# Cross-attention layers and MLP in split float32, two batch halves

A Trainium2 kernel in raw Bass, and a series of changes to it. Each change is traced through the code, then its result is given.

The program runs the batch in two halves of `HB = 4` items: a first cross-attention with 32 heads of 16, two more attention layers with 16 heads of 128, then an MLP in four groups. Float32 matmul operands are kept as a rounded `hi` part and a residual `lo` part, and `three` sums three matmul products of them in PSUM. The sync engine loads weights and tokens through the two slots of `raw`, and Pool splits them; the context goes through two `ctx_raw` buffers and is split by Scalar (`ctx_hi`) and Vector (`ctx_lo`). The Tensor engine fills the rotating PSUM tensors `pj`, `scores` and `tp` and the single `o_ps`, which Scalar and Vector evacuate. Counting semaphores order everything; their targets are running totals with one fixed increment per half, such as `PJ_H` or `RAW_H // 2`.

## The inputs

The reference program's inputs, by name, type and shape:

~~~text
x: float32 [8, 112, 512]
ctx_2048: float32 [8, 375, 512]
mask_Bx1xSxS2_ff0: float32 [8, 1, 112, 375]
L0_xattn_Wq: float32 [512, 512]
L0_xattn_bq: float32 [512]
L0_xattn_Wk: float32 [512, 128]
L0_xattn_bk: float32 [128]
L0_xattn_Wv: float32 [512, 128]
L0_xattn_bv: float32 [128]
L0_xattn_Wo: float32 [512, 512]
L0_xattn_bo: float32 [512]
L0_xattn_gamma: float32 [512]
L0_xattn_beta: float32 [512]
L1_xattn_ln1_scale: float32 [512]
L1_xattn_ln1_offset: float32 [512]
L1_xattn_wq1: float32 [512, 2048]
L1_xattn_bq1: float32 [2048]
L1_xattn_wk1: float32 [512, 2048]
L1_xattn_bk1: float32 [2048]
L1_xattn_wv1: float32 [512, 2048]
L1_xattn_bv1: float32 [2048]
L1_xattn_wo1: float32 [2048, 512]
L1_xattn_bo1: float32 [512]
L1_xattn_bias_k1: float32 [1, 1, 16, 128]
L1_xattn_bias_v1: float32 [1, 1, 16, 128]
L1_xattn_ln2_scale: float32 [512]
L1_xattn_ln2_offset: float32 [512]
L1_xattn_wq2: float32 [512, 2048]
L1_xattn_bq2: float32 [2048]
L1_xattn_wk2: float32 [512, 2048]
L1_xattn_bk2: float32 [2048]
L1_xattn_wv2: float32 [512, 2048]
L1_xattn_bv2: float32 [2048]
L1_xattn_wo2: float32 [2048, 512]
L1_xattn_bo2: float32 [512]
L1_xattn_bias_k2: float32 [1, 1, 16, 128]
L1_xattn_bias_v2: float32 [1, 1, 16, 128]
L1_xattn_ln_mlp_scale: float32 [512]
L1_xattn_ln_mlp_offset: float32 [512]
L1_xattn_w_fc1: float32 [512, 2048]
L1_xattn_b_fc1: float32 [2048]
L1_xattn_w_fc2: float32 [2048, 512]
L1_xattn_b_fc2: float32 [512]
~~~

## The kernel

This version passes the check below. Parts that the changes do not touch are left out, as marked.

~~~python
from contextlib import ExitStack
import concourse.bass as bass
from concourse import mybir
F32 = mybir.dt.float32
F32R = mybir.dt.float32r
ALU = mybir.AluOpType
ACT = mybir.ActivationFunctionType
AX_X = mybir.AxisListType.X
P = 128
B, L, S, D = 8, 112, 375, 512
HALVES = 2
HB = B // HALVES
T = HB * L
DC = D // P
SC = 3
KC = S // SC
SK = S + 1
NH0, HD0 = 32, 16
C0 = 4
HPC = NH0 // C0
KV2 = 2
ATT = 2
NH1, HD1 = 16, 128
G1 = 4
HPG = NH1 // G1
GW = HPG * HD1
MLPG = 4
# ... lines 28 to 30 left out
PJ, SCR, TP = 3, 2, 2
PJ_P = HB * SC
PJ_C = PJ_P + 12
PJ_CU = 15
PJ_W0 = PJ_C + C0 * PJ_CU
PJ_A = PJ_W0 + 6
PJ_GU = HPG + HB * (HPG + SC) + HB
PJ_AU = 6 + G1 * PJ_GU
PJ_M = PJ_A + ATT * PJ_AU
PJ_MU = 9
PJ_H = PJ_M + 6 + MLPG * PJ_MU
MID_P = HB * SC
MID_C = MID_P + 2 + HPC // 2
MID_CU = 9
MID_A = MID_C + C0 * MID_CU
MID_GU = HPG + HB * (HPG + SC)
MID_AU = HB + G1 * MID_GU
MID_M = MID_A + ATT * MID_AU
MID_H = MID_M + HB + MLPG * HPG
CH_KEYS = {1: 0, 2: 1, 3: 3, 4: 4}
CH_Q, CH_PLACED = 2, 5
PR_Q, PR_KEYS, PR_PLACED = 0, 1, 2
SC_CU, SC_GU = HB * HPC, HB * HPG
SC_A = C0 * SC_CU + 4
SC_H = SC_A + ATT * G1 * SC_GU
TP_CU = HB * HPC + 2 * HB + HB
TP_A = C0 * TP_CU
TP_H = TP_A + ATT * G1 * SC_GU
TM_CU = TP_CU - 2 * HB
TM_A = C0 * TM_CU
TM_H = TM_A + ATT * G1 * SC_GU
O_CU = 2 * HB
O_A = C0 * O_CU
O_H = O_A + ATT * G1 * HB
C1 = C0 + 1
WQ_H = C1 + ATT * G1 + MLPG
WK_H = C1 + ATT * G1
WV_H = 1 + ATT * G1
WO_H = 1 + ATT * G1 + MLPG
RAW_X = 2
RAW_C = RAW_X + DC
RAW_W0 = RAW_C + 2 * C1
RAW_A = RAW_W0 + DC
RAW_GU = 4 * DC
RAW_M = RAW_A + ATT * G1 * RAW_GU
RAW_H = RAW_M + MLPG * 2 * DC
assert PJ_H % PJ == 0 and PJ_A % PJ == 0 and PJ_GU % PJ == 0 and PJ_MU % PJ == 0
assert RAW_C % 2 == 0 and RAW_W0 % 2 == 0
PRM_LN = ATT * G1 * 16
PRM_B1 = PRM_LN + 3 * 8
PRM_C = PRM_B1 + 16
PRM_N = PRM_C + 2 + C0 * 3
CUR_A = 1 + 2 * C0
CUR_H = CUR_A + ATT * G1 + MLPG
CTX_H = HB * DC // 2
ST_H = (2 + ATT * G1) * HB
NL = ATT + 1
TP_ORDER = []
for n in range(HB * HPC):
    TP_ORDER.append(("probs", n))
    if n >= 9 and n % 4 == 1:
        TP_ORDER.append(("four", (n - 9) // 4))
    if n >= 14 and n % HPC == 6:
        TP_ORDER.append(("batch", (n - 14) // HPC))
TP_ORDER += [("four", 2 * HB - 2), ("four", 2 * HB - 1), ("batch", HB - 1)]
assert len(TP_ORDER) == TP_CU
def tp_unit(what, i):
    return TP_ORDER.index((what, i))
def tp_mid_unit(what, i):
    unit = tp_unit(what, i)
    return unit - sum(w == "four" for w, _ in TP_ORDER[:unit])
def xattn_program(nc, x, x_t, ctx_t, mask, wq0, wk0, wv0, wo0, wq, wk, wv, wo, w1, w2,
                  bias_v, bv, prm_in, rows_in, out):
    bv_hi_dram = nc.dram_tensor("bv_hi_scratch", (ATT * G1, GW), F32, kind="Internal").ap()
    bv_lo_dram = nc.dram_tensor("bv_lo_scratch", (ATT * G1, GW), F32, kind="Internal").ap()
    with ExitStack() as ctx:
        def sb(name, shape, dt=F32):
            return ctx.enter_context(nc.sbuf_tensor(name, shape, dt))
        def sem(name):
            return ctx.enter_context(nc.semaphore(name))
        ctx_hi = sb("ctx_hi", [P, DC, HB, SK], F32R)
        ctx_lo = sb("ctx_lo", [P, DC, HB, SK], F32R)
        h_hi = sb("h_hi", [P, DC, T], F32R)
        h_lo = sb("h_lo", [P, DC, T], F32R)
# ... lines 115 to 130 left out
        cur = sb("cur", [P, 16])
        ln_cur = sb("ln_cur", [P, 8])
        neg_max = sb("neg_max", [P, HPC])
        row_sum = sb("row_sum", [P, 2, HPC])
        inv_sum = sb("inv_sum", [P, HPC])
        stats = sb("stats", [P, HB, 6])
        mean_var = sb("mean_var", [P, HB, 2])
        std = sb("std", [P, HB])
        rstd = sb("rstd", [P, HB])
        eps = sb("eps", [P, 2])
        probs_flat = probs[:].rearrange("p h n -> p (h n)")
        tmp = [probs_flat[:, 512 * i:512 * i + 512] for i in range(3)]
        ctx_raw = [probs_flat[:, 768 * i:768 * i + 2 * S].rearrange("p (c n) -> p c n", c=2) for i in range(2)]
        xa = xacc[:].rearrange("p (b n) -> p b n", b=HB)
        mask_v = xacc[0:L, 0:HB * S].rearrange("p (b n) -> p b n", b=HB)
        q0_split = [qo_lo[:, e, :] for e in range(2)]
        place_sel = qo_lo[:].rearrange("p h n -> p (h n)")[:, 2 * T:2 * T + 2 * HPC * P].rearrange(
            "p (e j m) -> p e j m", e=2, j=HPC)
        o_t = xacc[0:32, 1536:1536 + T]
        pt0 = [[pt_hi[:], pt_lo[:]],
               [w["k"][:].rearrange("p c n -> p (c n)")[:, 512:512 + 4 * SC * L].rearrange(
                   "p (h n) -> p h n", h=4) for w in (w_hi, w_lo)]]
        k0 = [k_hi[:, 0, :], k_lo[:, 0, :]]
        v0 = [v[:].rearrange("p (n d) -> p n d", d=P) for v in (v_hi, v_lo)]
        v1 = [v[:].rearrange("p (c n) -> p c n", c=SC) for v in (v_hi, v_lo)]
# ... lines 156 to 160 left out
        pj = [ctx.enter_context(nc.psum_tensor(f"pj{i}", [P, 512], F32)) for i in range(PJ)]
        scores = [ctx.enter_context(nc.psum_tensor(f"scores{i}", [P, 512], F32)) for i in range(SCR)]
        tp = [ctx.enter_context(nc.psum_tensor(f"tp{i}", [P, 512], F32)) for i in range(TP)]
        o_ps = ctx.enter_context(nc.psum_tensor("o_ps", [P, 512], F32))
        pj_ready, pj_mid, pj_free = sem("pj_ready"), sem("pj_mid"), sem("pj_free")
        sc_ready = sem("sc_ready")
        tp_ready, tp_mid, tp_free = sem("tp_ready"), sem("tp_mid"), sem("tp_free")
        o_ready, o_mid, o_free = sem("o_ready"), sem("o_mid"), sem("o_free")
        max_ready, exp_ready = sem("max_ready"), sem("exp_ready")
        inv_ready, norm_ready = sem("inv_ready"), sem("norm_ready")
        raw_ready = [sem("raw_ready0"), sem("raw_ready1")]
        raw_free = [sem("raw_free0"), sem("raw_free1")]
        split_hi = sem("split_hi")
        w_ready = {n: sem(f"w{n}_ready") for n in "qkvo"}
        w_free = {n: sem(f"w{n}_free") for n in "qkvo"}
        tok_ready, ctx_ready = sem("tok_ready"), sem("ctx_ready")
        ctx_in, ctx_hi_ready, half_begun = [sem("ctx_in0"), sem("ctx_in1")], sem("ctx_hi_ready"), sem("half_begun")
        cur_ready, sel_zero, sel_ready = sem("cur_ready"), sem("sel_zero"), sem("sel_ready")
        v0c_ready, kbias_hi = sem("v0c_ready"), sem("kbias_hi")
        o_inv, o_nat_ready = sem("o_inv"), sem("o_nat_ready")
        qh_done = sem("qh_done")
        ln_chain, std_ready, xn_ready, ln_t, ln_par = (
            sem("ln_chain"), sem("std_ready"), sem("xn_ready"), sem("ln_t"), sem("ln_par"))
        post_ln, bias_added, stats_ready = sem("post_ln"), sem("bias_added"), sem("stats_ready")
        mask_in, x_in, rows_ready, bvrow_in, out_done = (
            sem("mask_in"), sem("x_in"), sem("rows_ready"), sem("bvrow_in"), sem("out_done"))
        setup_dma, setup_dve, setup_pool, setup_bv = (
            sem("setup_dma"), sem("setup_dve"), sem("setup_pool"), sem("setup_bv"))
        pool_passed, dve_passed, pe_passed = sem("pool_passed"), sem("dve_passed"), sem("pe_passed")
        block = ctx.enter_context(nc.Block())
        @block.sync
        def _(sp):
            sp.dma_start(prm[:], prm_in).then_inc(setup_dma, 16)
            sp.dma_start(xa[0:ATT * G1, 0, :], bias_v).then_inc(setup_dma, 16)
            sp.dma_start(xa[0:ATT * G1, 1, :], bv).then_inc(setup_dma, 16)
            def load(half_use, n, src, shape):
                slot = n % 2
                dst = raw[:, slot, 0:shape[0] * shape[1]]
                if shape[0] > 1:
                    dst = dst.rearrange("p (c n) -> p c n", c=shape[0])
                sp.wait_ge(raw_free[slot], half_use + n // 2 + 1)
                sp.dma_start(dst, src).then_inc(raw_ready[slot], 16)
            with sp.Fori(0, HALVES) as hf:
                base = hf * (RAW_H // 2)
                for i in range(2):
                    load(base, i, wv0[2 * i * P:(2 * i + 2) * P, :].rearrange(
                        "(c p) n -> p c n", p=P), (2, P))
                for i in range(CTX_H):
                    if i == 0:
                        sp.wait_ge(half_begun, hf + 1)
                    if i >= 2:
                        sp.wait_ge(ctx_ready, hf * CTX_H + i - 1)
                    sp.dma_start(ctx_raw[i % 2],
                                 ctx_t[2 * (i % 2) * P:2 * (i % 2) * P + 2 * P, bass.ds(hf * HB + i // 2, 1), :].rearrange(
                                     "(c p) b n -> p c (b n)", p=P)).then_inc(ctx_in[i % 2], 16)
                    if i in (1, 3, 5, 7):
                        c = i // 2
                        load(base, RAW_X + c, x_t[c * P:(c + 1) * P, bass.ds(hf * T, T)], (1, T))
                sp.wait_ge(out_done, hf * 16 + 16)
                sp.dma_start(mask_v, mask[bass.ds(hf * HB, HB), :, :].rearrange("b p n -> p b n")).then_inc(mask_in, 16)
                with sp.Fori(0, C1) as c:
                    cb = base + RAW_C // 2 + c
                    load(cb, 0, wq0[:, bass.ds(c * P, P)].rearrange("(c p) n -> p c n", p=P), (DC, P))
                    load(cb, 1, wk0[:, bass.ds(c * P, P)].rearrange("(c p) n -> p c n", p=P), (DC, P))
                for c in range(DC):
                    load(base, RAW_W0 + c, wo0[c * P:(c + 1) * P, :], (1, GW))
                with sp.Fori(0, ATT) as a:
                    with sp.Fori(0, G1) as g:
                        gb = base + RAW_A // 2 + (a * G1 + g) * (RAW_GU // 2)
                        for i, w in enumerate((wq, wk, wv)):
                            for c in range(DC):
                                load(gb, DC * i + c,
                                     w[bass.ds(a * D + c * P, P), bass.ds(g * GW, GW)], (1, GW))
                        for c in range(DC):
                            load(gb, 3 * DC + c,
                                 wo[bass.ds((a * G1 + g) * GW + c * P, P), :], (1, GW))
                with sp.Fori(0, MLPG) as m:
                    mb = base + RAW_M // 2 + m * DC
                    for c in range(DC):
                        load(mb, c, w1[c * P:(c + 1) * P, bass.ds(m * GW, GW)], (1, GW))
                    for c in range(DC):
                        load(mb, DC + c, w2[bass.ds(m * GW + c * P, P), :], (1, GW))
            sp.wait_ge(out_done, 16 * (HALVES + 1))
        @block.gpsimd
        def _(pool):
            nc.gpsimd.memset(ident[:], 0.0).then_inc(setup_pool, 1)
            nc.gpsimd.memset(eps[:, 0:1], EPS0)
            nc.gpsimd.memset(eps[:, 1:2], EPS1)
            nc.gpsimd.memset(ctx_hi[:, :, :, S:SK].bitcast(F32), 0.0)
            nc.gpsimd.memset(ctx_lo[:, :, :, S:SK].bitcast(F32), 0.0)
            pool.wait_ge(setup_pool, 1)
            nc.gpsimd.affine_select(out=ident[:], in_=ident[:], compare_op=ALU.not_equal, fill=1.0,
                                    base=0, pattern=[[-1, P]], channel_multiplier=1).then_inc(setup_pool, 1)
            for s in raw_free:
                pool.sem_inc(s, 1)
            def split(half_base, n, shape, hi, lo, signal, k):
                slot = n % 2
# ... lines 258 to 260 left out
                pool.wait_ge(raw_ready[slot], (half_base + (n // 2 + 1)) * 16)
                pool.sem_inc(pool_passed, 1)
                nc.gpsimd.tensor_scalar(hi, src, 1.0, 0.0, ALU.mult, ALU.add).then_inc(split_hi, 1)
                pool.wait_ge(split_hi, half_base * 2 + n + 1)
                nc.gpsimd.tensor_tensor(lo, src, hi.bitcast(F32), ALU.subtract).then_inc(signal, k)
                return slot
            def split_free(half_base, n, shape, hi, lo, signal, k, done):
                slot = split(half_base, n, shape, hi, lo, signal, k)
                pool.wait_ge(signal, done)
                pool.sem_inc(raw_free[slot], 1)
            def weights(half_base, n0, name, use, pieces=DC):
                pool.wait_ge(w_free[name], use + 1)
                for c in range(pieces):
                    if pieces == DC:
                        hi, lo, shape = w_hi[name][:, c, :], w_lo[name][:, c, :], (1, GW)
                    else:
                        wd = DC // pieces * P
                        hi, lo = (f[:, wd * c:wd * c + wd].rearrange("p (c n) -> p c n", n=P)
                                  for f in flat[name])
                        shape = (DC // pieces, P)
                    k = DC // pieces
                    split_free(half_base, n0 + c, shape, hi, lo, w_ready[name], k,
                               use * DC + k * (c + 1))
            with pool.Fori(0, HALVES) as hf:
                base = hf * (RAW_H // 2)
                pool.wait_ge(pj_free, hf * PJ_H + PJ)
                weights(base, 0, "v", hf * WV_H, pieces=2)
                for c in range(DC):
                    split_free(base, RAW_X + c, (1, T), h_hi[:, c, :], h_lo[:, c, :], tok_ready, 1,
                               hf * DC + c + 1)
                with pool.Fori(0, C1) as c:
                    weights(base + RAW_C // 2 + c, 0, "q", hf * WQ_H + c, pieces=1)
                    weights(base + RAW_C // 2 + c, 1, "k", hf * WK_H + c, pieces=1)
                weights(base, RAW_W0, "o", hf * WO_H)
                with pool.Fori(0, ATT) as a:
                    with pool.Fori(0, G1) as g:
                        gb = base + RAW_A // 2 + (a * G1 + g) * (RAW_GU // 2)
                        weights(gb, 0, "q", hf * WQ_H + C1 + a * G1 + g)
                        weights(gb, DC, "k", hf * WK_H + C1 + a * G1 + g)
                        weights(gb, 2 * DC, "v", hf * WV_H + 1 + a * G1 + g)
# ... lines 301 to 306 left out
        def _(pe):
            def three(dst, lhs, rhs, first, last):
                (l_hi, l_lo), (r_hi, r_lo) = lhs, rhs
                nc.tensor.matmul(dst, l_hi, r_hi, start=first, stop=False)
                nc.tensor.matmul(dst, l_hi, r_lo, start=False, stop=False)
                return nc.tensor.matmul(dst, l_lo, r_hi, start=False, stop=last)
            def transpose(dst, src, parts):
                return nc.tensor.transpose(dst, src, ident[0:parts, 0:parts])
# ... lines 315 to 335 left out
            def ln_stage(base, unit, nl):
                for b in range(HB):
                    pe.wait_ge(xn_ready, nl * HB + b + 1)
                    pe.wait_ge(pj_free, base + unit + b + 1)
                    for c in range(DC):
                        last = transpose(pj[(unit + b) % PJ][:, c * L:(c + 1) * L],
                                         tmp[0][0:L, c * P:(c + 1) * P], L)
                    last.then_inc(pj_ready, 3 if b == HB - 1 else 1)
            pe.wait_ge(setup_dve, 1)
            with pe.Fori(0, HALVES) as hf:
                pjb = hf * PJ_H
                for b in range(HB):
                    pe.wait_ge(ctx_ready, hf * CTX_H + 2 * (b + 1))
                    for s in range(SC):
                        unit = b * SC + s
                        pe.wait_ge(pj_free, pjb + unit + 1)
                        if unit == 0:
                            pe.wait_ge(w_ready["v"], hf * WV_H * DC + DC)
                        for c in range(DC):
                            last = three(pj[unit % PJ][0:KC, 0:P],
                                         [t[:, c, b, s * KC:(s + 1) * KC] for t in (ctx_hi, ctx_lo)],
                                         [f[:, c * P:(c + 1) * P] for f in flat["v"]],
                                         c == 0, c == DC - 1)
                        last.then_inc(pj_ready, 1)
                pe.wait_ge(tok_ready, hf * DC + DC)
                pe.sem_inc(pe_passed, 1)
                def queries0(base, unit, use, chunks):
                    if chunks[0] == 0:
                        pe.wait_ge(pj_free, base + unit + 1)
                        pe.wait_ge(w_ready["q"], use * DC + DC)
                    for c in chunks:
                        last = three(pj[unit % PJ][:, 0:T], [f[:, c * P:(c + 1) * P] for f in flat["q"]],
                                     (h_hi[:, c, :], h_lo[:, c, :]), c == 0, c == DC - 1)
                    if chunks[-1] == DC - 1:
                        last.then_inc(pj_ready, 1)
                def keys0(base, unit, use, b, chunks):
                    if chunks[0] == 0:
                        pe.wait_ge(pj_free, base + unit + 1)
                        pe.wait_ge(w_ready["k"], use * DC + DC)
                    for c in chunks:
                        last = three(pj[unit % PJ][:, 0:SK], [f[:, c * P:(c + 1) * P] for f in flat["k"]],
                                     (ctx_hi[:, c, b, :], ctx_lo[:, c, b, :]), c == 0, c == DC - 1)
                    if chunks[-1] == DC - 1:
                        last.then_inc(pj_ready, 1)
# ... lines 380 to 387 left out
                def scores0(csc, n):
                    b, j = n // HPC % HB, n % HPC
                    pe.wait_ge(max_ready, csc + n + 1)
                    nc.tensor.matmul(scores[n % SCR][0:L, 0:SK], qo_hi[:, j, b * L:(b + 1) * L],
                                     k0[b % 2], start=True, stop=True).then_inc(sc_ready, 1)
# ... lines 393 to 436 left out
                    def out_transpose0(b):
                        unit = tp_unit("batch", b)
                        pe.wait_ge(o_nat_ready, (hf * C0 + c8) * HB + b + 1)
                        pe.wait_ge(tp_free, ctp + unit + 1)
                        transpose(tp[unit % TP][:, 0:L],
                                  o_nat[0:L, :, :].rearrange("p h d -> p (h d)"), L).then_inc(tp_ready, 1)
# ... lines 443 to 559 left out
                        def out1(b):
                            pe.wait_ge(o_free, gof + b + 2)
                            out_part(gpj, hf * WO_H + ag + 1, PJ_GU - HB, b,
                                     [q[:, HPG:2 * HPG, :] for q in (qo_hi, qo_lo)])
# ... lines 564 to 573 left out
                pe.wait_ge(pj_free, pjb + PJ_M + 6 + PJ)
                pe.sem_inc(pe_passed, 1)
                with pe.Fori(0, MLPG) as m:
                    mpj = pjb + m * PJ_MU + (PJ_M + 6)
                    q_stage(mpj, hf * WQ_H + m + (C1 + ATT * G1), 0)
                    def ready2(h):
                        pe.wait_ge(pj_free, mpj + h + 1 + PJ)
# ... lines 581 to 584 left out
        def _(act):
            def move(dst, src, ready, n, bias=None, mid=None):
                act.wait_ge(ready, n)
                if bias is None:
                    i = nc.scalar.activation(dst, src, ACT.Copy)
                else:
                    i = nc.scalar.activation(dst, src, ACT.Identity, bias=bias)
                if mid is not None:
                    i.then_inc(mid, 1)
            def ln_std(nn, which):
                act.wait_ge(ln_chain, nn * 5 + 4)
                nc.scalar.activation(std[0:L, :], mean_var[0:L, :, 1], ACT.Sqrt,
                                     bias=eps[0:L, which:which + 1]).then_inc(std_ready, 1)
            def ln_stage(nl):
                for b in range(HB):
                    act.wait_ge(ln_t, (nl * HB + b + 1) * 4)
                    nc.scalar.activation(h_hi[:, :, b * L:(b + 1) * L],
                                         tmp[1][:, 0:T].rearrange("p (c l) -> p c l", c=DC),
                                         ACT.Copy).then_inc(pj_mid, 1)
            act.wait_ge(setup_bv, 3)
            act.dma_start(bv_hi_dram, pt_hi[:].rearrange("p h n -> p (h n)")[0:8, 0:GW].bitcast(F32)).then_inc(setup_dma, 16)
            act.dma_start(bv_lo_dram, pt_lo[:].rearrange("p h n -> p (h n)")[0:8, 0:GW].bitcast(F32)).then_inc(setup_dma, 16)
            act.wait_ge(setup_dma, 80)
            act.sem_inc(out_done, 16)
            act.wait_ge(setup_pool, 2)
            for s in w_free.values():
                act.sem_inc(s, 1)
            with act.Fori(0, HALVES) as hf:
                pjb = hf * PJ_H
                def split_ctx(i):
                    c = 2 * (i % 2)
                    act.wait_ge(ctx_in[i % 2], (hf * (CTX_H // 2) + i // 2 + 1) * 16)
                    nc.scalar.activation(ctx_hi[:, c:c + 2, i // 2, 0:S], ctx_raw[i % 2],
                                         ACT.Copy).then_inc(ctx_hi_ready, 1)
                for i in range(4):
                    split_ctx(i)
                for b in range(HB):
                    for s in range(SC):
                        unit = b * SC + s
                        move(v0[0][0:KC, unit, :], pj[unit % PJ][0:KC, 0:P], pj_ready, pjb + unit + 1,
                             mid=pj_mid)
                        if s < 2 and b < HB - 2:
                            split_ctx(2 * b + 4 + s)
                def queries0(base, unit):
                    act.wait_ge(pj_ready, base + unit + 1)
                    act.sem_inc(w_free["q"], 1)
                    nc.scalar.activation(q0_split[0], pj[unit % PJ][:, 0:T], ACT.Identity,
                                         bias=cur[:, 1:2]).then_inc(pj_mid, 1)
                def keys0(base, unit, b):
                    move(k0[b % 2], pj[unit % PJ][:, 0:SK], pj_ready, base + unit + 1,
                         bias=cur[:, 2:3], mid=pj_mid)
                def placed(base, unit, j):
                    move(qo_hi[:, j, :], pj[unit % PJ][:, 0:T], pj_ready, base + unit + 1, mid=pj_mid)
                def exps0(csc, n):
                    b, j, h = n // HPC, n % HPC, n % 4
                    act.wait_ge(max_ready, csc + n + 1 + SCR)
                    nc.scalar.activation(probs[0:L, h, 0:S], probs[0:L, h, 0:S], ACT.Exp,
                                         bias=neg_max[0:L, j:j + 1], scale=-1.0,
                                         accum_out=row_sum[0:L, b % 2, j:j + 1]).then_inc(exp_ready, 1)
# ... lines 644 to 654 left out
                with act.Fori(0, C0) as c8:
# ... lines 656 to 659 left out
                    def out0(b):
                        unit = tp_unit("batch", b)
                        act.wait_ge(tp_ready, ctp + unit + 1)
                        nc.scalar.activation(
                            ot0[0][:, bass.ds(c8, 1), b * L:(b + 1) * L].rearrange("p c l -> p (c l)"),
                            tp[unit % TP][:, 0:L], ACT.Identity, bias=cur[:, 0:1]).then_inc(tp_mid, 1)
                    def outputs(u):
                        move(o_t, o_ps[0:32, 0:T], o_ready, co + u + 1, mid=o_mid)
                    for n in range(SC_CU):
                        b, j, unit = n // HPC, n % HPC, tp_unit("probs", n)
                        if n >= 8 and n % 4 == 0:
                            outputs((n - 8) // 4)
                        move(pt0[n // 4 % 2][0][0:KC, n % 4, :], tp[unit % TP][0:KC, 0:SC * L], tp_ready,
                             ctp + unit + 1, mid=tp_mid)
                        exps0(csc, n + 3)
                        if j == 1:
# ... lines 676 to 678 left out
                            if b == HB - 2:
                                act.sem_inc(w_free["k"], 1)
                        if n == 15:
                            act.wait_ge(cur_ready, hf * CUR_H + 2 * c8 + 2)
# ... lines 683 to 694 left out
                act.wait_ge(exp_ready, hf * SC_H + SC_A + SCR)
                act.dma_start(xa[0:L, :, :], x[bass.ds(hf * T, T), :].rearrange("(b p) n -> p b n", p=L)).then_inc(x_in, 16)
                act.dma_start(probs_flat[0:L, :], rows_in[0:1, 0:3 * D].partition_broadcast(L)).then_inc(rows_ready, 16)
                ln_std(hf * 4, 0)
                with act.Fori(0, ATT) as a:
                    apj = pjb + a * PJ_AU + PJ_A
                    act.wait_ge(post_ln, hf * 2 * HB + 2 * HB)
                    act.dma_start(tmp[2][0:L, :], rows_in[0:1, bass.ds((a + 3) * D, D)].partition_broadcast(L)).then_inc(rows_ready, 16)
                    ln_std(hf * 4 + a + 1, 1)
                    ln_stage(hf * NL + a)
                    with act.Fori(0, G1) as g:
# ... lines 706 to 711 left out
                        def values1(b, s):
                            unit = HPG + b * (HPG + SC) + HPG + s
                            move(v1[0][0:KC, s, :], pj[unit % PJ][0:KC, :], pj_ready, gpj + unit + 1,
                                 mid=pj_mid)
                            if b == HB - 1 and s == SC - 1:
                                act.sem_inc(w_free["v"], 1)
                        def keys1(b, h):
                            unit = HPG + b * (HPG + SC) + h
                            move(k_hi[:, h, 0:S], pj[unit % PJ][:, 0:S], pj_ready, gpj + unit + 1,
                                 bias=cur[:, 4 + h:5 + h], mid=pj_mid)
                            if b == HB - 1 and h == HPG - 1:
                                act.sem_inc(w_free["k"], 1)
                        def exps1(b, h):
                            n = b * HPG + h
                            act.wait_ge(max_ready, gsc + n + 1 + SCR)
                            nc.scalar.activation(probs[0:L, h, 0:SK], scores[n % SCR][0:L, 0:SK], ACT.Exp,
                                                 bias=neg_max[0:L, h:h + 1],
                                                 accum_out=row_sum[0:L, 0, h:h + 1]).then_inc(exp_ready, 1)
                        def split_p(b, h):
                            n = b * HPG + h
                            move(pt_hi[0:KC + 1, h, :], tp[n % TP][0:KC + 1, 0:SC * L], tp_ready,
                                 gtp + n + 1, mid=tp_mid)
# ... lines 734 to 741 left out
                        act.wait_ge(o_ready, go)
                        act.dma_start(v1[0][KC:KC + 1, SC - 1, :].bitcast(F32), bv_hi_dram[bass.ds(ag, 1), :]).then_inc(bvrow_in, 16)
                        act.dma_start(v1[1][KC:KC + 1, SC - 1, :].bitcast(F32), bv_lo_dram[bass.ds(ag, 1), :]).then_inc(bvrow_in, 16)
                        for h in range(HPG):
                            if h == 2:
# ... lines 747 to 789 left out
                act.wait_ge(pj_free, pjb + PJ_H + PJ)
                act.dma_start(out[bass.ds(hf * T, T), :].rearrange("(b p) n -> p b n", p=L), xa[0:L, :, :]).then_inc(out_done, 16)
        @block.vector
        def _(dve):
            def lo_of(dst, src, hi, mid, n, signal, k=1, bias=None):
                dve.wait_ge(mid, n)
                if bias is None:
                    i = nc.vector.tensor_tensor(dst, src, hi.bitcast(F32), ALU.subtract)
                else:
                    i = nc.vector.scalar_tensor_tensor(dst, src, bias, hi.bitcast(F32), ALU.add, ALU.subtract)
                i.then_inc(signal, k)
            def ln_stat(b):
                nc.vector.bn_stats(stats[0:L, b, :], xa[0:L, b, :]).then_inc(stats_ready, 1)
# ... lines 803 to 810 left out
            def ln_stage(base, unit, nn, nl, st, mid0, par):
# ... lines 812 to 814 left out
                def normed(b):
                    nc.vector.tensor_scalar(tmp[0][0:L, :], xa[0:L, b, :], mean_var[0:L, b, 0:1],
                                            rstd[0:L, b:b + 1], ALU.subtract, ALU.mult).then_inc(xn_ready, 1)
                normed(0)
                for b in range(HB):
# ... lines 820 to 826 left out
                    if b + 1 < HB:
                        normed(b + 1)
                    lo_of(h_lo[:, :, b * L:(b + 1) * L], tmp[1][:, 0:T].rearrange("p (c l) -> p c l", c=DC),
                          h_hi[:, :, b * L:(b + 1) * L], pj_mid, mid0 + b + 1, pj_free,
                          3 if b == HB - 1 else 1)
# ... lines 832 to 835 left out
            def out_part(base, unit, b, pad=1, stat=True):
                dve.wait_ge(pj_ready, base + unit + b + 1)
                if b == HB - 1:
                    dve.sem_inc(w_free["o"], 1)
                k = pad if b == HB - 1 else 1
                nc.vector.tensor_tensor(xa[0:L, b, :], pj[(unit + b) % PJ][0:L, :], xa[0:L, b, :],
                                        ALU.add).then_inc(pj_free, k)
                if stat:
                    dve.wait_ge(pj_free, base + unit + b + k + PJ)
                    dve.sem_inc(dve_passed, 1)
                    ln_stat(b)
            def q_stage(base, mid0, done0):
                for h in range(HPG):
                    dve.wait_ge(pj_mid, mid0 + h + 1)
                    nc.vector.tensor_copy(qo_hi[:, h, :], tmp[h % 3][:, 0:T]).then_inc(qh_done, 1)
                    lo_of(qo_lo[:, h, :], tmp[h % 3][:, 0:T], qo_hi[:, h, :], qh_done, done0 + h + 1, pj_free)
            dve.wait_ge(setup_pool, 2)
            dve.sem_inc(pj_free, PJ)
            dve.sem_inc(max_ready, SCR)
            dve.sem_inc(exp_ready, SCR)
            dve.sem_inc(tp_free, TP)
            dve.sem_inc(o_free, 1)
            dve.wait_ge(setup_dma, 48)
            q1 = prm[:, 0:PRM_LN].rearrange("p (j e) -> p j e", e=16)[:, :, 0:HPG]
            nc.vector.tensor_scalar(q1, q1, SCALE1, None, ALU.mult).then_inc(setup_dve, 1)
            rows8 = xa[0:ATT * G1, :, :]
            nc.vector.tensor_tensor(rows8[:, 2, :], rows8[:, 0, :], rows8[:, 1, :], ALU.subtract).then_inc(setup_bv, 1)
            dve.wait_ge(setup_bv, 1)
            row_hi = pt_hi[:].rearrange("p h n -> p (h n)")[0:8, 0:GW]
            row_lo = pt_lo[:].rearrange("p h n -> p (h n)")[0:8, 0:GW]
            nc.vector.tensor_copy(row_hi, rows8[:, 2, :]).then_inc(setup_bv, 1)
            dve.wait_ge(setup_bv, 2)
            nc.vector.tensor_tensor(row_lo, rows8[:, 2, :], row_hi.bitcast(F32), ALU.subtract).then_inc(setup_bv, 1)
            dve.wait_ge(setup_dve, 1)
            with dve.Fori(0, HALVES) as hf:
                pjb = hf * PJ_H
                midb = hf * MID_H
                dve.wait_ge(pj_free, pjb + PJ)
                dve.sem_inc(half_begun, 1)
                nc.vector.memset(place_sel.bitcast(F32), 0.0).then_inc(sel_zero, 1)
                dve.wait_ge(sel_zero, hf + 1)
                for kv in range(KV2):
                    heads = ident[:, kv * 64:kv * 64 + 64].rearrange("p (j d) -> p j d", d=HD0)
                    for e in range(2):
                        for r in range(2):
                            at = 32 * kv + 64 * r + 16 * e
                            nc.vector.tensor_scalar(place_sel[:, e, 4 * kv:4 * kv + 4, at:at + HD0], heads,
                                                    SCALE0, None, ALU.mult).then_inc(sel_ready, 1)
                nc.vector.tensor_copy(cur[:, 1:3], prm[:, PRM_C:PRM_C + 2]).then_inc(cur_ready, 1)
                def split_ctx(i):
                    c, b = 2 * (i % 2), i // 2
                    lo_of(ctx_lo[:, c:c + 2, b, 0:S], ctx_raw[i % 2], ctx_hi[:, c:c + 2, b, 0:S],
                          ctx_hi_ready, hf * CTX_H + i + 1, ctx_ready)
                for i in range(4):
                    split_ctx(i)
                for b in range(HB):
                    for s in range(SC):
                        unit = b * SC + s
                        lo_of(v0[1][0:KC, unit, :], pj[unit % PJ][0:KC, 0:P], v0[0][0:KC, unit, :],
                              pj_mid, midb + unit + 1, pj_free)
                        if s < 2 and b < HB - 2:
                            split_ctx(2 * b + 4 + s)
                def queries0(base, unit, mid):
                    lo_of(q0_split[1], pj[unit % PJ][:, 0:T], q0_split[0], pj_mid, mid + 1, pj_free,
                          bias=cur[:, 1:2])
                def keys0(base, unit, mid, b):
                    dve.wait_ge(pj_mid, mid + 1)
                    nc.vector.scalar_tensor_tensor(
                        k0[b % 2][64:P, :], pj[unit % PJ][64:P, 0:SK], cur[64:P, 2:3],
                        k0[b % 2][64:P, :].bitcast(F32), ALU.add, ALU.subtract).then_inc(pj_free, 1)
                def placed(base, unit, mid, j):
                    if j % 2 == 1:
                        dve.wait_ge(pj_mid, mid + j // 2 + 1)
                        dve.wait_ge(pj_free, base + unit + PJ)
                        dve.sem_inc(pj_free, 3 if j == HPC - 1 else 1)
                    else:
                        dve.wait_ge(pj_ready, base + unit + 1)
                        nc.vector.tensor_copy(qo_hi[:, j, :], pj[unit % PJ][:, 0:T]).then_inc(pj_free, 1)
                def max0(csc, n):
                    b, j = n // HPC % HB, n % HPC
                    dve.wait_ge(sc_ready, csc + n + 1)
                    dve.sem_inc(dve_passed, 1)
                    nc.vector.tensor_tensor_reduce(
                        probs[0:L, n % 4, 0:S], scores[n % SCR][0:L, 0:S], mask_v[:, b, :], -1.0, 3.0e38,
                        ALU.add, ALU.min, neg_max[0:L, j:j + 1]).then_inc(max_ready, 1)
                ppj, pmid = pjb + PJ_P, midb + MID_P
# ... lines 922 to 924 left out
                for j in range(4):
                    placed(ppj, PR_PLACED + j, pmid + 2, j)
                dve.wait_ge(mask_in, hf * 16 + 16)
                for n in range(4):
                    max0(hf * SC_H, n)
                    placed(ppj, PR_PLACED + 4 + n, pmid + 2, 4 + n)
                with dve.Fori(0, C0) as c8:
# ... lines 932 to 937 left out
                    def sum_outputs(u):
                        unit = tp_unit("four", u)
                        dve.wait_ge(tp_ready, ctp + unit + 1)
                        nc.vector.tensor_reduce(
                            o_nat[0:L, 4 * (u % 2):4 * (u % 2) + 4, :],
                            tp[unit % TP][0:L, 0:P].rearrange("p (h e d) -> p h d e", e=2, d=HD0),
                            AX_X, ALU.add).then_inc(tp_free, 1)
                    def inverse_sums(b):
                        dve.wait_ge(exp_ready, csc + HPC * (b + 1) + SCR)
                        nc.vector.reciprocal(inv_sum[0:L, :], row_sum[0:L, b % 2, :]).then_inc(o_inv, 1)
                    def scale_outputs(b):
                        dve.wait_ge(o_inv, ob + b + 1)
                        dve.wait_ge(tp_free, ctp + tp_unit("four", 2 * b + 1) + 1 + TP)
                        nc.vector.tensor_tensor(o_nat[0:L], o_nat[0:L],
                                                inv_sum[0:L, :].unsqueeze(2).broadcast_to([L, HPC, HD0]),
                                                ALU.mult).then_inc(o_nat_ready, 1)
                    def out0(b):
                        n = tp_unit("batch", b)
                        dst = [o[:, bass.ds(c8, 1), b * L:(b + 1) * L].rearrange("p c l -> p (c l)") for o in ot0]
                        lo_of(dst[1], tp[n % TP][:, 0:L], dst[0], tp_mid,
                              ctm + tp_mid_unit("batch", b) + 1, tp_free,
                              bias=cur[:, 0:1])
                    def chunk_operands():
                        dve.wait_ge(tp_free, ctp + TP)
                        dve.wait_ge(pj_free, cpj + PJ)
                        nc.vector.tensor_copy(cur[:, 0:2], prm[:, bass.ds(c8 * 3 + (PRM_C + 2), 2)]).then_inc(cur_ready, 1)
                        for e, v in enumerate(v0):
                            nc.vector.tensor_copy(
# ... lines 966 to 968 left out
                    for n in range(SC_CU):
# ... lines 970 to 985 left out
                        if n == 18:
                            dve.wait_ge(pj_free, cpj + CH_KEYS[HB - 1] + 1 + PJ)
                            nc.vector.tensor_copy(cur[:, 2:3], prm[:, bass.ds(c8 * 3 + (PRM_C + 4), 1)]).then_inc(cur_ready, 1)
                        if n >= 9 and n % 4 == 1:
                            sum_outputs((n - 9) // 4)
# ... lines 991 to 1023 left out
                with dve.Fori(0, ATT) as a:
# ... lines 1025 to 1028 left out
                    with dve.Fori(0, G1) as g:
# ... lines 1030 to 1036 left out
                        def keys1(b, h):
                            unit = HPG + b * (HPG + SC) + h
                            lo_of(k_lo[:, h, 0:S], pj[unit % PJ][:, 0:S], k_hi[:, h, 0:S], pj_mid,
                                  gmid + unit + 1, pj_free, bias=cur[:, 4 + h:5 + h])
                        def values1(b, s):
                            unit = HPG + b * (HPG + SC) + HPG + s
                            lo_of(v1[1][0:KC, s, :], pj[unit % PJ][0:KC, :], v1[0][0:KC, s, :], pj_mid,
                                  gmid + unit + 1, pj_free)
                        def max1(b, h):
                            n = b * HPG + h
                            dve.wait_ge(sc_ready, gsc + n + 1)
                            nc.vector.tensor_reduce(neg_max[0:L, h:h + 1], scores[n % SCR][0:L, 0:SK], AX_X,
                                                    ALU.max, negate=True).then_inc(max_ready, 1)
# ... lines 1050 to 1056 left out
                        def split_p(b, h):
                            n = b * HPG + h
                            lo_of(pt_lo[0:KC + 1, h, :], tp[n % TP][0:KC + 1, 0:SC * L],
                                  pt_hi[0:KC + 1, h, :], tp_mid, gtm + n + 1, tp_free)
# ... lines 1061 to 1069 left out
                        dve.wait_ge(o_free, gof + 1)
                        nc.vector.tensor_copy(cur[:], prm[:, bass.ds(ag * 16, 16)]).then_inc(cur_ready, 1)
                        dve.wait_ge(cur_ready, hf * CUR_H + ag + CUR_A + 1)
                        kb = cur[:, 8:12].unsqueeze(2)
# ... lines 1074 to 1111 left out
                with dve.Fori(0, MLPG) as m:
                    mpj = pjb + m * PJ_MU + (PJ_M + 6)
                    dve.wait_ge(pj_ready, mpj + 1)
                    dve.wait_ge(o_free, (hf + 1) * (ATT * G1 * HB) + 1)
                    nc.vector.tensor_copy(cur[:, 0:HPG], prm[:, bass.ds(m * HPG + PRM_B1, HPG)]).then_inc(cur_ready, 1)
                    q_stage(mpj, midb + m * HPG + (MID_M + HB), (hf * (ATT * G1 + MLPG) + m + ATT * G1) * HPG)
                    for b in range(HB):
                        out_part(mpj, HPG, b, pad=2, stat=False)
def kernel(**inputs):
# ... lines 1121 to 1126 left out
    def columns(v, n):
        return v.reshape(n, P).T
    def both(name):
        return np.stack([i[f"{L1}{name}1"], i[f"{L1}{name}2"]])
    def rep_kv(a):
        s = a.shape[:-1]
        return np.repeat(a.reshape(*s, 8, 1, HD0), 4, axis=-2).reshape(*s, D)
    def and_first(w):
        return np.concatenate([w, w[:, 0:P]], axis=1)
    def rep_keys(a):
        s = a.shape[:-1]
        twice = np.repeat(a.reshape(*s, C0, 1, KV2, 1, HD0), 2, axis=-2)
        return np.repeat(twice, 2, axis=-4).reshape(*s, D)
# ... lines 1140 to 1162 left out
    for name, a in arrays.items():
        sent[f"in_{name}"] = np.ascontiguousarray(a)
        args.append(nc.dram_tensor(f"in_{name}", a.shape, mybir.dt.float32, kind="ExternalInput").ap())
    args.append(nc.dram_tensor("out", (B * L, D), mybir.dt.float32, kind="ExternalOutput").ap())
# ... lines 1167 to 1170 left out
~~~

## The check

Each version is built for the chip and then run in the instruction-level simulator with its race detector on. The run must end, and the outputs must be finite and agree with the reference within bounds. A version can fail by a data race (a PSUM bank conflict among them), a semaphore race, a deadlock, NaN or inf, wrong values, a read of memory that it has not written, or a refusal by the build. The simulator fills memory that was never written with NaN and refuses most reads of bytes that still belong to an earlier tile.

## Change 1, to the kernel above

~~~diff
--- before.py
+++ after.py
@@ -67,7 +67,7 @@
 WK_H = C1 + ATT * G1
 WV_H = 1 + ATT * G1
 WO_H = 1 + ATT * G1 + MLPG
-RAW_X = 2
+RAW_X = 2 + HB * DC
 RAW_C = RAW_X + DC
 RAW_W0 = RAW_C + 2 * C1
 RAW_A = RAW_W0 + DC
@@ -82,7 +82,6 @@
 PRM_N = PRM_C + 2 + C0 * 3
 CUR_A = 1 + 2 * C0
 CUR_H = CUR_A + ATT * G1 + MLPG
-CTX_H = HB * DC // 2
 ST_H = (2 + ATT * G1) * HB
 NL = ATT + 1
 TP_ORDER = []
@@ -174,7 +173,7 @@
         w_ready = {n: sem(f"w{n}_ready") for n in "qkvo"}
         w_free = {n: sem(f"w{n}_free") for n in "qkvo"}
         tok_ready, ctx_ready = sem("tok_ready"), sem("ctx_ready")
-        ctx_in, ctx_hi_ready, half_begun = [sem("ctx_in0"), sem("ctx_in1")], sem("ctx_hi_ready"), sem("half_begun")
+        ctx_in, ctx_hi_ready, half_begun = sem("ctx_in"), sem("ctx_hi_ready"), sem("half_begun")
         cur_ready, sel_zero, sel_ready = sem("cur_ready"), sem("sel_zero"), sem("sel_ready")
         v0c_ready, kbias_hi = sem("v0c_ready"), sem("kbias_hi")
         o_inv, o_nat_ready = sem("o_inv"), sem("o_nat_ready")
@@ -205,19 +204,13 @@
                 for i in range(2):
                     load(base, i, wv0[2 * i * P:(2 * i + 2) * P, :].rearrange(
                         "(c p) n -> p c n", p=P), (2, P))
-                for i in range(CTX_H):
-                    if i == 0:
-                        sp.wait_ge(half_begun, hf + 1)
-                    if i >= 2:
-                        sp.wait_ge(ctx_ready, hf * CTX_H + i - 1)
-                    sp.dma_start(ctx_raw[i % 2],
-                                 ctx_t[2 * (i % 2) * P:2 * (i % 2) * P + 2 * P, bass.ds(hf * HB + i // 2, 1), :].rearrange(
-                                     "(c p) b n -> p c (b n)", p=P)).then_inc(ctx_in[i % 2], 16)
-                    if i in (1, 3, 5, 7):
-                        c = i // 2
-                        load(base, RAW_X + c, x_t[c * P:(c + 1) * P, bass.ds(hf * T, T)], (1, T))
-                sp.wait_ge(out_done, hf * 16 + 16)
-                sp.dma_start(mask_v, mask[bass.ds(hf * HB, HB), :, :].rearrange("b p n -> p b n")).then_inc(mask_in, 16)
+                for b in range(HB):
+                    for c in range(DC):
+                        load(base, 2 + b * DC + c,
+                             ctx_t[c * P:(c + 1) * P, bass.ds(hf * HB + b, 1), :].rearrange(
+                                 "p b n -> p (b n)"), (1, S))
+                for c in range(DC):
+                    load(base, RAW_X + c, x_t[c * P:(c + 1) * P, bass.ds(hf * T, T)], (1, T))
                 with sp.Fori(0, C1) as c:
                     cb = base + RAW_C // 2 + c
                     load(cb, 0, wq0[:, bass.ds(c * P, P)].rearrange("(c p) n -> p c n", p=P), (DC, P))
@@ -285,6 +278,11 @@
                 base = hf * (RAW_H // 2)
                 pool.wait_ge(pj_free, hf * PJ_H + PJ)
                 weights(base, 0, "v", hf * WV_H, pieces=2)
+                for b in range(HB):
+                    for c in range(DC):
+                        split_free(base, 2 + b * DC + c, (1, S), ctx_hi[:, c, b, 0:S],
+                                   ctx_lo[:, c, b, 0:S], ctx_ready, 1,
+                                   hf * (HB * DC) + b * DC + c + 1)
                 for c in range(DC):
                     split_free(base, RAW_X + c, (1, T), h_hi[:, c, :], h_lo[:, c, :], tok_ready, 1,
                                hf * DC + c + 1)
@@ -345,7 +343,7 @@
             with pe.Fori(0, HALVES) as hf:
                 pjb = hf * PJ_H
                 for b in range(HB):
-                    pe.wait_ge(ctx_ready, hf * CTX_H + 2 * (b + 1))
+                    pe.wait_ge(ctx_ready, hf * (HB * DC) + (b + 1) * DC)
                     for s in range(SC):
                         unit = b * SC + s
                         pe.wait_ge(pj_free, pjb + unit + 1)
@@ -611,20 +609,13 @@
                 act.sem_inc(s, 1)
             with act.Fori(0, HALVES) as hf:
                 pjb = hf * PJ_H
-                def split_ctx(i):
-                    c = 2 * (i % 2)
-                    act.wait_ge(ctx_in[i % 2], (hf * (CTX_H // 2) + i // 2 + 1) * 16)
-                    nc.scalar.activation(ctx_hi[:, c:c + 2, i // 2, 0:S], ctx_raw[i % 2],
-                                         ACT.Copy).then_inc(ctx_hi_ready, 1)
-                for i in range(4):
-                    split_ctx(i)
+                act.wait_ge(out_done, hf * 16 + 16)
+                act.dma_start(mask_v, mask[bass.ds(hf * HB, HB), :, :].rearrange("b p n -> p b n")).then_inc(mask_in, 16)
                 for b in range(HB):
                     for s in range(SC):
                         unit = b * SC + s
                         move(v0[0][0:KC, unit, :], pj[unit % PJ][0:KC, 0:P], pj_ready, pjb + unit + 1,
                              mid=pj_mid)
-                        if s < 2 and b < HB - 2:
-                            split_ctx(2 * b + 4 + s)
                 def queries0(base, unit):
                     act.wait_ge(pj_ready, base + unit + 1)
                     act.sem_inc(w_free["q"], 1)
@@ -871,7 +862,6 @@
                 pjb = hf * PJ_H
                 midb = hf * MID_H
                 dve.wait_ge(pj_free, pjb + PJ)
-                dve.sem_inc(half_begun, 1)
                 nc.vector.memset(place_sel.bitcast(F32), 0.0).then_inc(sel_zero, 1)
                 dve.wait_ge(sel_zero, hf + 1)
                 for kv in range(KV2):
@@ -882,19 +872,11 @@
                             nc.vector.tensor_scalar(place_sel[:, e, 4 * kv:4 * kv + 4, at:at + HD0], heads,
                                                     SCALE0, None, ALU.mult).then_inc(sel_ready, 1)
                 nc.vector.tensor_copy(cur[:, 1:3], prm[:, PRM_C:PRM_C + 2]).then_inc(cur_ready, 1)
-                def split_ctx(i):
-                    c, b = 2 * (i % 2), i // 2
-                    lo_of(ctx_lo[:, c:c + 2, b, 0:S], ctx_raw[i % 2], ctx_hi[:, c:c + 2, b, 0:S],
-                          ctx_hi_ready, hf * CTX_H + i + 1, ctx_ready)
-                for i in range(4):
-                    split_ctx(i)
                 for b in range(HB):
                     for s in range(SC):
                         unit = b * SC + s
                         lo_of(v0[1][0:KC, unit, :], pj[unit % PJ][0:KC, 0:P], v0[0][0:KC, unit, :],
                               pj_mid, midb + unit + 1, pj_free)
-                        if s < 2 and b < HB - 2:
-                            split_ctx(2 * b + 4 + s)
                 def queries0(base, unit, mid):
                     lo_of(q0_split[1], pj[unit % PJ][:, 0:T], q0_split[0], pj_mid, mid + 1, pj_free,
                           bias=cur[:, 1:2])
~~~

The change routes the context through `raw` slots to Pool, which writes `ctx_hi` and `ctx_lo` in place of the Scalar/Vector `split_ctx`, and moves the mask load to the Scalar queue. Two things are to be checked: whether `load` and `split_free` number their uses of each `raw` slot alike in both halves, and whether the `mask_v` transfer starts only after all earlier accesses to those `xacc` bytes have finished.

`load` and Pool both start a half at `base = hf * (RAW_H // 2)`. The `wv0` pieces are uses 0 and 1, the context `2 + b * DC + c` is 2 to 17, `x_t` is 18 to 21, and `RAW_C`, `RAW_W0` and `RAW_H` become 22, 32 and 196, all even. `load` waits for `raw_free[slot]` at `half_use + n // 2 + 1`; `split` waits for `raw_ready[slot]` at 16 times that number. `split_free` raises `raw_free[slot]` only once `signal` counts the subtraction that reads the slot last. So each slot has 98 uses per half, one in flight, numbered alike. The Tensor engine's `hf * (HB * DC) + (b + 1) * DC` counts Pool's four chunks per batch, and Pool's wait for `pj_free` at `hf * PJ_H + PJ` keeps half 1's chunks behind half 0's last reads of the context.

`mask_v` is `xacc[0:L, 0:HB * S]`. In half 0, `act.sem_inc(out_done, 16)` follows `setup_bv` 3, Vector's last read of `rows8`, and `setup_dma` 80, all five setup transfers. In half 1 the wait is for 32, the full count of the transfer from `xa` to `out`, issued behind `pj_free` at `PJ_H + PJ`. Earlier accesses have finished both times.

Verdict: it passes the check.

Result: the version passed the check.

## Change 2, on top of change 1

~~~diff
--- before.py
+++ after.py
@@ -67,7 +67,7 @@
 WK_H = C1 + ATT * G1
 WV_H = 1 + ATT * G1
 WO_H = 1 + ATT * G1 + MLPG
-RAW_X = 2 + HB * DC
+RAW_X = 2
 RAW_C = RAW_X + DC
 RAW_W0 = RAW_C + 2 * C1
 RAW_A = RAW_W0 + DC
@@ -82,6 +82,7 @@
 PRM_N = PRM_C + 2 + C0 * 3
 CUR_A = 1 + 2 * C0
 CUR_H = CUR_A + ATT * G1 + MLPG
+CTX_H = HB * DC // 2
 ST_H = (2 + ATT * G1) * HB
 NL = ATT + 1
 TP_ORDER = []
@@ -343,7 +344,7 @@
             with pe.Fori(0, HALVES) as hf:
                 pjb = hf * PJ_H
                 for b in range(HB):
-                    pe.wait_ge(ctx_ready, hf * (HB * DC) + (b + 1) * DC)
+                    pe.wait_ge(ctx_ready, hf * CTX_H + 2 * (b + 1))
                     for s in range(SC):
                         unit = b * SC + s
                         pe.wait_ge(pj_free, pjb + unit + 1)
@@ -609,8 +610,13 @@
                 act.sem_inc(s, 1)
             with act.Fori(0, HALVES) as hf:
                 pjb = hf * PJ_H
-                act.wait_ge(out_done, hf * 16 + 16)
-                act.dma_start(mask_v, mask[bass.ds(hf * HB, HB), :, :].rearrange("b p n -> p b n")).then_inc(mask_in, 16)
+                def split_ctx(i):
+                    c = 2 * (i % 2)
+                    act.wait_ge(ctx_in, (hf * CTX_H + i + 1) * 16)
+                    nc.scalar.activation(ctx_hi[:, c:c + 2, i // 2, 0:S], ctx_raw[i % 2],
+                                         ACT.Copy).then_inc(ctx_hi_ready, 1)
+                for i in range(4):
+                    split_ctx(i)
                 for b in range(HB):
                     for s in range(SC):
                         unit = b * SC + s
@@ -862,6 +868,7 @@
                 pjb = hf * PJ_H
                 midb = hf * MID_H
                 dve.wait_ge(pj_free, pjb + PJ)
+                dve.sem_inc(half_begun, 1)
                 nc.vector.memset(place_sel.bitcast(F32), 0.0).then_inc(sel_zero, 1)
                 dve.wait_ge(sel_zero, hf + 1)
                 for kv in range(KV2):
@@ -872,11 +879,19 @@
                             nc.vector.tensor_scalar(place_sel[:, e, 4 * kv:4 * kv + 4, at:at + HD0], heads,
                                                     SCALE0, None, ALU.mult).then_inc(sel_ready, 1)
                 nc.vector.tensor_copy(cur[:, 1:3], prm[:, PRM_C:PRM_C + 2]).then_inc(cur_ready, 1)
+                def split_ctx(i):
+                    c, b = 2 * (i % 2), i // 2
+                    lo_of(ctx_lo[:, c:c + 2, b, 0:S], ctx_raw[i % 2], ctx_hi[:, c:c + 2, b, 0:S],
+                          ctx_hi_ready, hf * CTX_H + i + 1, ctx_ready)
+                for i in range(4):
+                    split_ctx(i)
                 for b in range(HB):
                     for s in range(SC):
                         unit = b * SC + s
                         lo_of(v0[1][0:KC, unit, :], pj[unit % PJ][0:KC, 0:P], v0[0][0:KC, unit, :],
                               pj_mid, midb + unit + 1, pj_free)
+                        if s < 2 and b < HB - 2:
+                            split_ctx(2 * b + 4 + s)
                 def queries0(base, unit, mid):
                     lo_of(q0_split[1], pj[unit % PJ][:, 0:T], q0_split[0], pj_mid, mid + 1, pj_free,
                           bias=cur[:, 1:2])
~~~

The change restores `split_ctx` on Vector and, on Scalar, its definition and first four calls, the `CTX_H` counts and `RAW_X = 2`, drops Scalar's mask load, and leaves the sync and Pool loops unaltered. Two things are to be checked: whether each wait on `ctx_in` and `mask_in` has a transfer that raises it to the awaited count, and whether the context and `x_t` uses of `raw` keep distinct numbers that agree with `RAW_X` and `RAW_H`.

The sync loop's context transfers are sixteen `load` calls, which raise `raw_ready[slot]`; Scalar's `split_ctx` waits for `ctx_in` at 16, and Vector behind it for `ctx_hi_ready`. Both stop there, and the diff takes out the transfer that raised `mask_in`. In `raw`, the context has uses 2 to 17 and `x_t` repeats 2 to 5. Both places are faulty, but the stall ends nothing while Pool and the Tensor engine still run, and the `x_t` loads come after use 17.

Before that, Pool adds 1 to `ctx_ready` per chunk, on its write of `ctx_lo[:, c, b, 0:S]`. The Tensor engine waits for `hf * CTX_H + 2 * (b + 1)`, which is 2 for the first batch: chunks 0 and 1. Unit 0 then runs `for c in range(DC)` with no wait inside. Its `l_lo` product for chunk 2 reads `ctx_lo[:, 2, 0, 0:125]`, which Pool writes after `ctx_hi` and counts as 3. Chunk 3 is not even loading at count 2, since its slot is released after that. The matmuls read `ctx_lo` bytes that have not yet been written.

Verdict: it reads memory that it has not written, or goes out of bounds.

Result: the version read memory that it had not written, or went out of bounds.

~~~text
RuntimeError: Attempt to read data for sbuf tensor ctx_lo (id: 7) accessed memory that's uninitialized
~~~

## Change 3, to the kernel above

~~~diff
--- before.py
+++ after.py
@@ -174,7 +174,7 @@
         w_ready = {n: sem(f"w{n}_ready") for n in "qkvo"}
         w_free = {n: sem(f"w{n}_free") for n in "qkvo"}
         tok_ready, ctx_ready = sem("tok_ready"), sem("ctx_ready")
-        ctx_in, ctx_hi_ready, half_begun = [sem("ctx_in0"), sem("ctx_in1")], sem("ctx_hi_ready"), sem("half_begun")
+        ctx_in, ctx_hi_ready, half_begun = sem("ctx_in"), sem("ctx_hi_ready"), sem("half_begun")
         cur_ready, sel_zero, sel_ready = sem("cur_ready"), sem("sel_zero"), sem("sel_ready")
         v0c_ready, kbias_hi = sem("v0c_ready"), sem("kbias_hi")
         o_inv, o_nat_ready = sem("o_inv"), sem("o_nat_ready")
@@ -212,7 +212,7 @@
                         sp.wait_ge(ctx_ready, hf * CTX_H + i - 1)
                     sp.dma_start(ctx_raw[i % 2],
                                  ctx_t[2 * (i % 2) * P:2 * (i % 2) * P + 2 * P, bass.ds(hf * HB + i // 2, 1), :].rearrange(
-                                     "(c p) b n -> p c (b n)", p=P)).then_inc(ctx_in[i % 2], 16)
+                                     "(c p) b n -> p c (b n)", p=P)).then_inc(ctx_in, 16)
                     if i in (1, 3, 5, 7):
                         c = i // 2
                         load(base, RAW_X + c, x_t[c * P:(c + 1) * P, bass.ds(hf * T, T)], (1, T))
@@ -613,7 +613,7 @@
                 pjb = hf * PJ_H
                 def split_ctx(i):
                     c = 2 * (i % 2)
-                    act.wait_ge(ctx_in[i % 2], (hf * (CTX_H // 2) + i // 2 + 1) * 16)
+                    act.wait_ge(ctx_in, (hf * CTX_H + i + 1) * 16)
                     nc.scalar.activation(ctx_hi[:, c:c + 2, i // 2, 0:S], ctx_raw[i % 2],
                                          ACT.Copy).then_inc(ctx_hi_ready, 1)
                 for i in range(4):
~~~

The change replaces the two per-slot `ctx_in` semaphores with one, which every context transfer increments and on which Scalar's `split_ctx` waits for a running total. Two things are to be checked: whether `ctx_in` at `(hf * CTX_H + i + 1) * 16` implies that transfer `i` has landed entirely in `ctx_raw[i % 2]`, and whether the `ctx_ready` wait keeps each `ctx_raw` slot unwritten until both of its readers finish.

In `for i in range(CTX_H)`, transfer 0 waits for `half_begun` and transfer 1 waits for nothing more, because the `ctx_ready` wait begins at `i >= 2`. Both are then in flight, one into `ctx_raw[0]` and one into `ctx_raw[1]`, and each adds 16 to `ctx_in`. The Trainium skill's DMA page says that a transfer's engines finish independently, each posting its own +1, and that two transfers in flight on one semaphore can fill a count together. Scalar's `split_ctx(0)` waits for `ctx_in` at 16. Transfer 1 can supply part of the 16 while rows of transfer 0 are still landing. The count therefore does not say that `ctx_raw[0]` is complete.

From 2 on, transfer `i` waits for `ctx_ready` at `hf * CTX_H + i - 1`, so Vector has finished `split_ctx(i - 2)`, and Vector's `lo_of` had waited for Scalar's `ctx_hi_ready`. Slot reuse is ordered. The same wait lets transfer 2 start while transfer 1 is in flight, so later totals are ambiguous too. On the chip, Scalar can split stale data into `ctx_hi`.

Verdict: it fails with a semaphore race.

Result: the version failed with a semaphore race.

~~~text
SemaphoreRace: Activation (I-3559) waits for semaphore $129 ctx_in >= 16, which can be met by SP (I-77) (incremented it to 16) and also by SP (I-82) (incremented it to 32): on hardware the wait may pass after either.
~~~
